# A change to a kernel

A Trainium2 kernel in raw Bass for eight cores. Each change is traced through the code before it is run; then its result is given, and at the end why.

## The inputs

From the reference program:

~~~python
kernel_name = 'mk_recurrent_d1_jaxref_1024_50e3e6'
def setup_inputs(seed: int = 0):
    np.random.seed(seed)
    _w = jnp.asarray
    def _L0_attn_setup():
        import jax, jax.numpy as jnp
        import numpy as np
        N_HEADS = 8
        HEAD_DIM = 128
        D_MODEL = N_HEADS * HEAD_DIM
        B, T = (4, 4096)
        FORGET_LB = 0.9
        RMS_EPS = 1e-06
        def _rmsnorm(x, w):
            var = jnp.mean(x * x, axis=-1, keepdims=True)
            return x * jax.lax.rsqrt(var + RMS_EPS) * w
        key = jax.random.key(seed)
        ks = jax.random.split(key, 4)
        x = jax.random.normal(ks[0], (B, T, D_MODEL), dtype=jnp.float32)
        norm_w = jnp.ones((D_MODEL,), dtype=jnp.float32)
        w_forget = jax.random.normal(ks[1], (D_MODEL, D_MODEL), dtype=jnp.float32) * 0.02
        w_input = jax.random.normal(ks[2], (D_MODEL, D_MODEL), dtype=jnp.float32) * 0.02
        w_output = jax.random.normal(ks[3], (D_MODEL, D_MODEL), dtype=jnp.float32) * 0.02
        return {'x': x, 'norm_w': norm_w, 'w_forget': w_forget, 'w_input': w_input, 'w_output': w_output}
    _L0_attn_in = _L0_attn_setup()
    def _L0_ffn_setup():
        import jax, jax.numpy as jnp
        import numpy as np
        H = 1024
        I = 4096
        E = 4
        LN_EPS = 1e-12
        def _layer_norm(x, gamma, beta, eps=LN_EPS):
            mu = jnp.mean(x, axis=-1, keepdims=True)
            var = jnp.mean(jnp.square(x - mu), axis=-1, keepdims=True)
            return (x - mu) * jax.lax.rsqrt(var + eps) * gamma + beta
        key = jax.random.key(seed)
        ks = jax.random.split(key, 8)
        B, S = (4, 512)
        scale = 0.02
        return {'hidden_states': jax.random.normal(ks[0], (B, S, H), jnp.float32), 'W_router': jax.random.normal(ks[1], (H, E), jnp.float32) * scale, 'W1': jax.random.normal(ks[2], (E, H, I), jnp.float32) * scale, 'b1': jax.random.normal(ks[3], (E, I), jnp.float32) * scale, 'Wo': jax.random.normal(ks[4], (I, H), jnp.float32) * scale, 'bo': jax.random.normal(ks[5], (H,), jnp.float32) * scale, 'ln_gamma': jnp.ones((H,), jnp.float32), 'ln_beta': jnp.zeros((H,), jnp.float32)}
    _L0_ffn_in = _L0_ffn_setup()
    _d = {
        "L0_attn_x": _L0_attn_in["x"],
        "L0_attn_norm_w": _L0_attn_in["norm_w"],
        "L0_attn_w_forget": _L0_attn_in["w_forget"],
        "L0_attn_w_input": _L0_attn_in["w_input"],
        "L0_attn_w_output": _L0_attn_in["w_output"],
        "L0_ffn_W_router": _L0_ffn_in["W_router"],
        "L0_ffn_W1": _L0_ffn_in["W1"],
        "L0_ffn_b1": _L0_ffn_in["b1"],
        "L0_ffn_Wo": _L0_ffn_in["Wo"],
        "L0_ffn_bo": _L0_ffn_in["bo"],
        "L0_ffn_ln_gamma": _L0_ffn_in["ln_gamma"],
        "L0_ffn_ln_beta": _L0_ffn_in["ln_beta"],
    }
    _x0 = _d["L0_attn_x"]
    _d["L0_attn_x"] = jax.random.normal(jax.random.fold_in(jax.random.key(seed), 1), (16, 2048, 1024), dtype=_x0.dtype)
    del _x0
    return _d
~~~

## The kernel

This version passes the check below. Parts that the changes do not touch are left out, as marked.

~~~python
import contextlib
import numpy as np
import concourse.bass as bass
import concourse.mybir as mybir
from concourse.bass_utils import run_bass_kernel_spmd
F32 = mybir.dt.float32
BF16 = mybir.dt.bfloat16
I32 = mybir.dt.int32
AF = mybir.ActivationFunctionType
OP = mybir.AluOpType
AX = mybir.AxisListType
D = 1024
KC = 8
T = 4096
TT = 512
NT = 8
SUB = 4
NB = 32
I_FF = 4096
IC = 32
E = 4
SL = 8
CH = 4
SW = 374
NSLOT = (T + E * (SW - 1)) // SW
SB = 3
XS = 128 * SB
NBK = SB * NSLOT
NR = 4
ROW = T + 384
ES = CH * 128
EPS1 = 1e-5
EPS2 = 1e-6
# ... lines 34 to 44 stand in the diff
SUMS_FROM = {2: 5, 3: 11, 4: 16, 5: 23, 6: 28, 7: 35}
PE_AT = {q: [] for q in range(NT * KC)}
SUMS_AT = {3: [(1, 0), (1, 1)], 4: [(1, 2), (1, 3)]}
STAT_AT, ROOT_AT, XR_AT, XN_AT = {2: 1}, {5: 1}, {3: [(1, 0)], 4: [(1, 1)]}, {6: (1, 0), 7: (1, 1)}
# ... lines 49 to 56 left out
    XR_AT[_q + 5], XR_AT[_q + 6] = [(_t, 0)], [(_t, 1)]
    XN_AT[_q + 7], XN_AT[_q + 8] = (_t, 0), (_t, 1)
    PE_AT[_q + 13].append(("R", _t))
for _t in range(1, NT):
# ... lines 61 to 67 stand in the diff
        tr["T", 0, k] = len(tr)
    for step, which in (("F", "f"), ("O", "o")):
        for i in range(16):
            pjn[step, i] = len(pjn)
        for q in range(EARLY):
            pjn[which, q] = len(pjn)
    for q in range(EARLY, NT * KC):
        pjn["f", q] = len(pjn)
        pjn["o", q] = len(pjn)
    for q in range(NT * KC):
        if q >= KC:
            tr["Y", q // KC - 1, q % KC] = len(tr)
        for what in PE_AT[q]:
            if what[0] == "T":
# ... lines 82 to 92 stand in the diff
def build_core():
    nc = bass.Bass("TRN2", target_bir_lowering=False)
    xin = nc.dram_tensor("x", [T, D], F32, kind="ExternalInput").ap()
    wf = nc.dram_tensor("wf", [D, D], F32, kind="ExternalInput").ap()
# ... lines 97 to 99 left out
    wr = nc.dram_tensor("wr", [D, E], F32, kind="ExternalInput").ap()
    w1 = nc.dram_tensor("w1", [E, D, I_FF], F32, kind="ExternalInput").ap()
    b1 = nc.dram_tensor("b1", [E, I_FF], F32, kind="ExternalInput").ap()
# ... lines 103 to 107 left out
    xnr = nc.dram_tensor("xnr", [T, D], BF16, kind="Internal").ap()
    ysr = nc.dram_tensor("ysr", [T, D], BF16, kind="Internal").ap()
    inter = nc.dram_tensor("inter", [NT, 128, IC, TT], BF16, kind="Internal").ap()
    at_ = {"c": OFF_C}
    def place(name, shape, dt, off):
        return nc.alloc_sbuf_tensor_at(name, shape, dt, offset=off)
# ... lines 114 to 119 left out
    ident_bf = cst("ident_bf", [128, 128], BF16)
# ... lines 121 to 129 left out
    b1cm = cst("b1cm", [128, E * IC], F32)
    b1sel = cst("b1sel", [128, NSLOT * IC], F32)
# ... lines 132 to 135 left out
    lg_all = cst("lg_all", [128, NB * E], F32)
    jvec = cst("jvec", [128, NSLOT], F32)
    idx_s = cst("idx_s", [128, NBK], I32)
    assert at_["c"] >= OFF_C + 8 * KB
    idx_u = cst("idx_u", [128, NB], I32)
    eoff_i = cst("eoff_i", [128, NSLOT], I32)
    start_i = cst("start_i", [128, NSLOT], I32)
    sm = cst("sm", [128, 256], F32)
    vs_bf = [cst("vs_bf0", [128, TT], BF16), cst("vs_bf1", [128, TT], BF16)]
    uts = cst("uts", [128, 32], F32)
    xr = [place("xr0", [128, SUB * D], BF16, OFF_W1), place("xr1", [128, SUB * D], BF16, OFF_W1 + 8 * KB)]
    xn = place("xn", [128, SUB * D], BF16, OFF_W1 + 16 * KB)
    junk = place("junk", [128, D], BF16, OFF_W1 + 24 * KB)
    junk2 = place("junk2", [128, D], BF16, OFF_W1 + 26 * KB)
# ... lines 150 to 156 stand in the diff
    xrT = [place("xrT%d" % i, [128, KC * TT], BF16, OFF_XT + 32 * KB + 8 * KB * i) for i in range(4)]
    wi_nat = place("wi_nat", [128, KC * D], BF16, OFF_XT + 48 * KB)
    r_slot = place("r_slot", [128, NB * 2 * NBK], BF16, OFF_XT + 64 * KB)
    r_unit = place("r_unit", [128, NB * 2 * NB], BF16, OFF_XT + 70 * KB)
    f_sb = [place("f_sb%d" % i, [128, TT], F32, OFF_ST + 2 * KB * i) for i in range(4)]
    o_sb = [place("o_sb%d" % i, [128, TT], F32, OFF_ST + 8 * KB + 2 * KB * i) for i in range(4)]
    u_sb = [place("u_sb%d" % i, [128, TT], F32, OFF_ST + 16 * KB + 2 * KB * i) for i in range(2)]
    s_sb = [place("s_sb%d" % i, [128, TT], F32, OFF_ST + 20 * KB + 2 * KB * i) for i in range(2)]
    wow_nat = place("wow_nat", [128, KC * D], BF16, OFF_W1 + 48 * KB)
    ytm = [place("ytm%d" % h, [128, SUB * TT], BF16, OFF_XT + 74 * KB + 4 * KB * h) for h in range(2)]
    hidx = place("hidx", [128, KC * 128], F32, OFF_ST + 16 * KB)
    wf_nat = place("wf_nat", [128, KC * D], BF16, OFF_LO)
    work = place("work", [128, 512], F32, OFF_ST + 24 * KB)
    bias_step = place("bias_step", [128, NSLOT * IC], F32, OFF_XT + 82 * KB)
    yfm = [place("yfm0", [128, KC * TT], BF16, OFF_LO), place("yfm1", [128, KC * TT], BF16, OFF_LO + 8 * KB)]
    w1k = [[place("w1_%d_%d" % (b, k), [128, E * ES], BF16, OFF_W1 + 32 * KB * b + 4 * KB * k) for k in range(KC)]
           for b in range(2)]
    xT = place("xT", [128, NSLOT * KC * XS], BF16, OFF_XT)
# ... lines 175 to 190 left out
    with es:
        bank = [es.enter_context(nc.psum_tensor("bank%d" % i, [128, TT], F32)) for i in range(8)]
        pj = bank[0:3]
        vb = bank[3:5]
        tr = [bank[5].bitcast(BF16), bank[6].bitcast(BF16)]
        wt = [bank[i].bitcast(BF16) for i in range(3)]
        vl = bank[7]
        def sem(name):
            return es.enter_context(nc.semaphore(name))
        d_x = [sem("d_x0"), sem("d_x1")]
        d_wr, d_wi = sem("d_wr"), sem("d_wi")
        d_wf, d_wo = [sem("d_wf0"), sem("d_wf1")], [sem("d_wo0"), sem("d_wo1")]
        d_cst, d_rep = sem("d_cst"), sem("d_rep")
        d_xn, d_y = sem("d_xn"), [sem("d_y0"), sem("d_y1")]
        d_g = [sem("d_g%d" % i) for i in range(XG)]
        d_w1 = [sem("d_w1a"), sem("d_w1b")]
        d_st = [sem("d_st%d" % i) for i in range(NR)]
        d_wos = [sem("d_wos%d" % i) for i in range(8)]
# ... lines 209 to 218 stand in the diff
        tr_R, tr_F = [sem("tr_R0"), sem("tr_R1")], [sem("tr_F0"), sem("tr_F1")]
        vl_R, vl_F = sem("vl_R"), sem("vl_F")
        pj_R, pj_F = [sem("pj_R%d" % i) for i in range(3)], [sem("pj_F%d" % i) for i in range(3)]
        vb_R, vb_F = [sem("vb_R0"), sem("vb_R1")], [sem("vb_F0"), sem("vb_F1")]
        cs_R, wv_R = sem("cs_R"), sem("wv_R")
        w_R, w_F = [sem("w_R%d" % i) for i in range(NWB)], [sem("w_F%d" % i) for i in range(NWB)]
        u_R = sem("u_R")
        TR, VL, PJ = counts()
        def nth(n, of):
            return n // of + 1
        def g_of(s, ch, j):
            if s == 0 and ch < FC:
# ... lines 231 to 236 stand in the diff
            return 16 * sum(row(c) == r for c in range(rows))
        with nc.Block() as block:
            @block.sync
            def _(sy):
# ... lines 241 to 247 left out
                def store_xn(t):
                    sy.wait_ge(v_norm, t + 1)
                    sy.dma_start(
                        out=xnr[t * TT:(t + 1) * TT, :].rearrange("(s p) d -> p s d", p=128),
                        in_=xn[:, :].rearrange("p (s d) -> p s d", s=SUB),
                    ).then_inc(d_xn, 16)
                def store_y(t, h):
                    for i in (4 * h + 2, 4 * h + 3):
                        n = TR["Y", t, i]
                        sy.wait_ge(tr_F[n % 2], nth(n, 2))
# ... lines 258 to 266 left out
                for i in range(13, 16):
                    n = PJ["O", i]
                    sy.wait_ge(pj_R[n % 3], nth(n, 3))
# ... lines 270 to 284 left out
                for c in range(IC):
                    last = g_of(c // CH, c % CH, NSLOT - 1)
                    sy.wait_ge(w_F[last % NWB], nth(last, NWB))
# ... lines 288 to 295 left out
                    if c == 30:
                        free = g_of(SL - 1, CH - 1, 2)
                        sy.wait_ge(w_R[free % NWB], nth(free, NWB))
# ... lines 299 to 301 left out
                for r in range(NR):
                    sy.wait_ge(d_st[r], stored(r, IC))
                sy.dma_start(out=it[0][1][:, 12 * TT:16 * TT], in_=inter[0, :, 28:32, :]).then_inc(d_it[0][1], 16)
                sy.wait_ge(w_R[(NG1 - 1) % NWB], nth(NG1 - 1, NWB))
                for dst, src in ((bo_rep, bo), (gam_rep, gam), (bet_rep, bet)):
                    sy.dma_start(out=dst[:, :], in_=src[:].rearrange("(o d) -> o d", o=1).broadcast_to([128, D])).then_inc(d_rep, 16)
# ... lines 308 to 312 left out
                sy.wait_ge(d_out[0], 16 * (NB // 2))
                sy.wait_ge(d_out[1], 16 * (NB // 2))
            @block.gpsimd
            def _(g):
# ... lines 317 to 321 left out
                g.iota(jvec[:, :], [[1, NSLOT]], channel_multiplier=0, allow_small_or_imprecise_dtypes=True)
                g.memset(wvp[:, :], 0.0)
                g.drain().then_inc(g_prep, 1)
# ... lines 325 to 334 left out
                def fmax(n):
                    gf = PJ["f", n]
                    g.wait_ge(pj_F[gf % 3], nth(gf, 3))
                    g.tensor_scalar(f_sb[n % 4][:, :], f_sb[n % 4][:, :], 2.0, FORGET_LB, OP.min, OP.max).then_inc(g_fmax, 1)
                def gather(b):
# ... lines 340 to 352 stand in the diff
                        in_=w1[:, k * 128:(k + 1) * 128, s * ES:(s + 1) * ES].rearrange("e p i -> p e i"),
                    ).then_inc(d_w1[s % 2], 16)
# ... lines 355 to 362 stand in the diff
                        g.wait_ge(d_xn, 16 * NT)
                        load_w1(0)
                    if n >= 60:
                        gather(2 * (n - 60))
# ... lines 367 to 379 stand in the diff
                    load_w1(s)
                for q in range(8):
                    if q % 4 == 0:
                        last = g_of(SL - 2 + q // 4, CH - 1, NSLOT - 1)
                        g.wait_ge(w_R[last % NWB], nth(last, NWB))
# ... lines 385 to 388 left out
                def gather_unit(n):
# ... lines 390 to 392 left out
                    off = bass.IndirectOffsetOnAxis(ap=idx_u[:, n:n + 1], axis=0)
                    g.indirect_dma_start(out=xnu[b][:, :], out_offset=None, in_=xnr[:, :], in_offset=off).then_inc(d_gu[b], 16)
                    g.indirect_dma_start(out=yu[b][:, :], out_offset=None, in_=ysr[:, :], in_offset=off).then_inc(d_gu[b], 16)
                    g.indirect_dma_start(out=xu[b][:, :], out_offset=None, in_=xin[:, :], in_offset=off).then_inc(d_gu[b], 16)
                def unit(n):
# ... lines 398 to 401 left out
                    g.tensor_tensor(xnb[n % 2][:, :], xnu[b][:, :], bo_rep[:, :], OP.add).then_inc(g_xnb, 1)
                    g.tensor_tensor(yu[b][:, :], yu[b][:, :], xnu[b][:, :], OP.add).then_inc(g_su, 1)
# ... lines 404 to 407 left out
                for h in range(2):
                    g.wait_ge(d_y[h], 16 * NT)
# ... lines 410 to 412 left out
                for r in range(NR):
                    g.wait_ge(d_st[r], stored(r, IC))
# ... lines 415 to 423 left out
                g.wait_ge(d_out[0], 16 * (NB // 2))
                g.wait_ge(d_out[1], 16 * (NB // 2))
            @block.tensor
            def _(te):
                def fill_tr(n):
                    if n >= 2:
                        te.wait_ge(tr_F[n % 2], n // 2)
# ... lines 431 to 433 left out
                def emptied_tr(last):
                    te.wait_ge(tr_F[last % 2], nth(last, 2))
                    te.wait_ge(tr_F[(last - 1) % 2], nth(last - 1, 2))
                def fill_vl(step):
                    if VL[step] >= 1:
                        te.wait_ge(vl_F, VL[step])
                def do_T(t, k):
# ... lines 441 to 443 left out
                    for sub in range(SUB):
                        ins = te.transpose(tr[n % 2][:, sub * 128:(sub + 1) * 128],
                                           xr[t % 2][:, sub * D + k * 128:sub * D + (k + 1) * 128], ident_bf[:, :])
                    ins.then_inc(tr_R[n % 2], 1)
                def do_R(t):
# ... lines 449 to 452 left out
                    for sub in range(SUB):
                        for k in range(KC):
                            ins = te.matmul(vl[:, sub * E:(sub + 1) * E],
                                            xrT[t % 4][:, k * TT + sub * 128:k * TT + (sub + 1) * 128],
                                            wr_bf[:, k * E:(k + 1) * E], start=(k == 0), stop=(k == KC - 1))
                    ins.then_inc(vl_R, 1)
                def do_wT(step, nat, landed):
                    for h in range(2):
                        te.wait_ge(landed[h], 16)
                        for k in range(KC):
                            n = PJ[step, KC * h + k]
                            fill_pj(n)
                            for i in range(4):
                                j = 4 * h + i
                                ins = te.transpose(wt[n % 3][:, i * 128:(i + 1) * 128],
                                                   nat[:, j * D + k * 128:j * D + (k + 1) * 128], ident_bf[:, :])
                            ins.then_inc(pj_R[n % 3], 1)
# ... lines 470 to 473 left out
                def do_W():
                    te.wait_ge(d_wi, 16)
                    for k in range(KC):
                        for h in range(KC):
                            ins = te.matmul(vb[1][:, k * KC + h:k * KC + h + 1],
                                            wi_nat[:, h * D + k * 128:h * D + (k + 1) * 128], ones_bf[:, 0:1],
                                            start=True, stop=True)
                    ins.then_inc(wv_R, 1)
                def do_V(t):
# ... lines 483 to 487 left out
                    for k in range(KC):
                        ins = te.matmul(vl[:, :], wvp[:, k * 128:(k + 1) * 128], xrT[t % 4][:, k * TT:(k + 1) * TT],
                                        start=(k == 0), stop=(k == KC - 1))
                    ins.then_inc(vl_R, 1)
                def do_Y(t, i):
                    h, sub = i // 4, i % 4
                    te.wait_ge(v_y, KC * t + 4 * (h + 1))
                    n = TR["Y", t, i]
                    fill_tr(n)
                    for j in range(4):
                        c = 4 * h + j
                        ins = te.transpose(tr[n % 2][:, j * 128:(j + 1) * 128],
                                           yfm[t % 2][:, c * TT + sub * 128:c * TT + (sub + 1) * 128], ident_bf[:, :])
                    ins.then_inc(tr_R[n % 2], 1)
                def do_S(i):
                    fill_vl(("S", i))
                    if i == 1:
                        te.wait_ge(v_oh, 1)
# ... lines 506 to 517 stand in the diff
                    fill_pj(n)
                    for k in range(KC):
                        ins = te.matmul(pj[n % 3][:, :], wT[:, k * D + c * 128:k * D + (c + 1) * 128],
                                        xrT[t % 4][:, k * TT:(k + 1) * TT], start=(k == 0), stop=(k == KC - 1))
                    ins.then_inc(pj_R[n % 3], 1)
                def heads(q):
                    t, c = q // KC, q % KC
                    if c == 0:
                        te.wait_ge(vl_F, VL["V", t] + 1)
# ... lines 527 to 530 left out
                def others(q):
                    for what in PE_AT[q]:
                        if what[0] == "T":
                            do_T(what[1], what[2])
                        elif what[0] == "R":
# ... lines 536 to 546 left out
                for i in range(13, 16):
                    te.wait_ge(pj_F[PJ["F", i] % 3], nth(PJ["F", i], 3))
# ... lines 549 to 551 left out
                for i in range(13, 16):
                    te.wait_ge(pj_F[PJ["O", i] % 3], nth(PJ["O", i], 3))
# ... lines 554 to 560 left out
                for q in range(EARLY, NT * KC):
# ... lines 562 to 569 left out
                    if q >= 57:
                        for j in range(2 * (q - 57), 2 * (q - 57) + 2):
                            r = te.alloc_register("expert%d" % j)
                            te.reg_load(r, eoff_i[0:1, j:j + 1])
# ... lines 574 to 580 stand in the diff
                        w = min(128, SW - 128 * h)
# ... lines 582 to 588 stand in the diff
                    if n >= NWB:
                        te.wait_ge(w_F[n % NWB], n // NWB)
                    elif n >= 4:
                        te.wait_ge(vb_F[n - 4], NT * KC // 2)
                    elif n == 3:
                        te.wait_ge(vl_F, len(VL))
# ... lines 595 to 601 left out
                    for k in range(KC):
                        ins = te.matmul(bank[W1BANKS[n % NWB]][:, 0:SW], w1k[s % 2][k][:, bass.ds(v, 128)],
                                        xT[:, (j * KC + k) * XS:(j * KC + k) * XS + SW],
                                        start=(k == 0), stop=(k == KC - 1))
                        te.free_register(bass.RegisterHandle(name=ins.ins.ins[1].regref, engine=te.engine))
                    ins.then_inc(w_R[n % NWB], 1)
                    for r in held:
# ... lines 609 to 615 stand in the diff
                te.wait_ge(d_w1[0], 128)
                for j in range(NSLOT):
                    for i in range(max(FC, SB)):
                        if i < SB and j + 1 < NSLOT:
                            do_G(j + 1, i)
                        if i == 0:
                            emptied_tr(TR["G", SB * j + SB - 1, 1])
                        if i < FC:
                            first(0, i, j)
# ... lines 625 to 630 stand in the diff
                    for j in range(NSLOT):
                        first(c // CH, c % CH, j)
                for i in range(NWB):
                    last = NG1 - 1 - i
                    te.wait_ge(w_F[last % NWB], nth(last, NWB))
                emptied_tr(len(TR) - 1)
                def second(u, c, half, b):
                    return te.matmul(bank[2 * (u % 4) + half][:, :],
                                     it[b][c // 16][:, (c % 16) * TT + (u % 4) * 128:(c % 16) * TT + (u % 4) * 128 + 128],
                                     wo_sb[c // 16][:, (c % 16) * D + half * TT:(c % 16) * D + (half + 1) * TT],
                                     start=(c == 0), stop=(c == IC - 1))
                te.wait_ge(d_it[0][0], 16)
                for c in range(IC):
# ... lines 644 to 647 left out
                    for u in range(4):
                        second(u, c, 0, 0)
                        ins = second(u, c, 1, 0)
                        if c == IC - 1:
                            ins.then_inc(u_R, 1)
                for u in range(4, NB):
# ... lines 654 to 658 left out
                    for c in range(IC):
                        second(u, c, 0, t % 2)
                        ins = second(u, c, 1, t % 2)
                    ins.then_inc(u_R, 1)
            def gelu(sc, s, ch, j):
# ... lines 664 to 672 left out
                sc.wait_ge(w_R[n % NWB], nth(n, NWB))
                ins = sc.activation(st[row(c)][:, bass.ds(v, SW)], bank[W1BANKS[n % NWB]][:, 0:SW], AF.Gelu,
                                    bias=b1sel[:, j * IC + c:j * IC + c + 1])
                ins.then_inc(w_F[n % NWB], 1)
# ... lines 677 to 680 left out
            def _(sc):
# ... lines 682 to 698 left out
                def ev_T(t, k):
                    n = TR["T", t, k]
                    sc.wait_ge(tr_R[n % 2], nth(n, 2))
                    sc.copy(xrT[t % 4][:, k * TT:(k + 1) * TT], tr[n % 2][:, 0:TT]).then_inc(tr_F[n % 2], 1)
                def ev_wT(step, dst):
                    for i in range(1, 16, 2):
                        n = PJ[step, i]
                        h, k = i // KC, i % KC
                        sc.wait_ge(pj_R[n % 3], nth(n, 3))
                        sc.activation(dst[:, k * D + h * TT:k * D + (h + 1) * TT], wt[n % 3][:, 0:TT], AF.Identity,
                                      scale=norw_cm[:, k:k + 1]).then_inc(pj_F[n % 3], 1)
                def ev_R(t):
                    sc.wait_ge(vl_R, VL["R", t] + 1)
                    sc.copy(lg_all[:, t * SUB * E:(t + 1) * SUB * E], vl[:, 0:SUB * E]).then_inc(vl_F, 1)
                def ev_V(t):
                    sc.wait_ge(vl_R, VL["V", t] + 1)
                    sc.copy(vs_bf[t % 2][:, :], vl[:, :]).then_inc(vl_F, 1)
                def ev_Y(t, i):
# ... lines 717 to 720 left out
                    sc.wait_ge(tr_R[n % 2], nth(n, 2))
                    sc.copy(ytm[h][:, sub * TT:(sub + 1) * TT], tr[n % 2][:, 0:TT]).then_inc(tr_F[n % 2], 1)
                def gate(q, which, dst):
                    n = PJ[which, q]
                    sc.wait_ge(pj_R[n % 3], nth(n, 3))
                    if q >= 4 and which == "f":
                        sc.wait_ge(v_y, q - 3)
                    sc.activation(dst[q % 4][:, :], pj[n % 3][:, :], AF.Sigmoid).then_inc(pj_F[n % 3], 1)
# ... lines 729 to 754 left out
                for q in range(NT * KC):
# ... lines 756 to 761 left out
                def ev_G(j, h, half):
                    n = TR["G", SB * j + h, half]
                    if j == 12 and h == 0:
                        for i in range(2):
                            sc.wait_ge(d_y[i], 16 * NT)
                    sc.wait_ge(tr_R[n % 2], nth(n, 2))
                    w = min(128, SW - 128 * h)
                    sc.copy(xT[:, j * KC * XS:(j + 1) * KC * XS].rearrange("p (k n) -> p k n", k=KC)
                            [:, 4 * half:4 * half + 4, h * 128:h * 128 + w],
                            tr[n % 2][:, 0:TT].rearrange("p (k n) -> p k n", k=4)[:, :, 0:w]).then_inc(tr_F[n % 2], 1)
# ... lines 772 to 781 stand in the diff
                    if j == 0:
                        for i in range(KC):
                            ev_Y(NT - 1, i)
                for c in range(FC, IC):
                    for j in range(NSLOT):
                        gelu(sc, c // CH, c % CH, j)
                for n in range(NB):
# ... lines 789 to 793 left out
            def _(v):
# ... lines 795 to 806 left out
                def make_xr(t, half):
                    q = stt[t % 2]
                    if half == 0:
# ... lines 810 to 812 left out
                        if t >= 2:
                            for k in (KC - 2, KC - 1):
                                last = TR["T", t - 2, k]
                                v.wait_ge(tr_R[last % 2], nth(last, 2))
# ... lines 817 to 830 left out
                def ev_wT(step, dst):
                    for i in range(0, 16, 2):
                        n = PJ[step, i]
                        h, k = i // KC, i % KC
                        v.wait_ge(pj_R[n % 3], nth(n, 3))
                        v.tensor_scalar(dst[:, k * D + h * TT:k * D + (h + 1) * TT], wt[n % 3][:, 0:TT],
                                        norw_cm[:, k:k + 1], None, OP.mult).then_inc(pj_F[n % 3], 1)
                def do_chunk(n):
                    t, c = n // KC, n % KC
                    go = PJ["o", n]
                    v.wait_ge(vb_R[n % 2], nth(n, 2))
                    v.wait_ge(g_fmax, n + 1)
                    v.scalar_tensor_tensor(u_sb[n % 2][:, :], f_sb[n % 4][:, :], 1.0, vb[n % 2][:, :],
                                           OP.subtract, OP.mult).then_inc(vb_F[n % 2], 1)
# ... lines 845 to 848 left out
                    v.wait_ge(pj_F[go % 3], nth(go, 3))
                    if t >= 2 and c == 0:
                        for i in (KC - 2, KC - 1):
                            last = TR["Y", t - 2, i]
                            v.wait_ge(tr_R[last % 2], nth(last, 2))
                    v.tensor_copy(carry[:, c:c + 1], s_sb[n % 2][:, TT - 1:TT])
                    v.tensor_tensor(yfm[t % 2][:, c * TT:(c + 1) * TT], o_sb[n % 4][:, :], s_sb[n % 2][:, :],
                                    OP.mult).then_inc(v_y, 1)
# ... lines 857 to 864 left out
                def sort1():
                    lg = lg_all[:, :].rearrange("p (b e) -> p b e", e=E)
                    mx = sm[:, 0:NB]
                    v.wait_ge(vl_F, VL["R", NT - 1] + 1)
# ... lines 869 to 871 left out
                    ge = [sm[:, 32 + 32 * e:64 + 32 * e] for e in range(E)]
# ... lines 873 to 890 left out
                    v.drain().then_inc(v_oh, 1)
                oh = sm[:, 32:160]
                lo, pos, spos = sm[:, 160:192], sm[:, 208:240], sm[:, 0:32]
                end, cnt, need = sm[:, 192:196], sm[:, 196:200], sm[:, 200:204]
                cs, sh, dsh = uts[:, 0:4], uts[:, 4:8], uts[:, 8:12]
                lo_bf, hi_bf = dig_bf[:, 0:NB], dig_bf[:, NB:2 * NB]
                pre, tot, cum, one = [work[:, 128 * i:128 * (i + 1)] for i in range(4)]
                slot = work[:, 0:32]
                eo, stv, gap, hi = [work[:, 128 + 32 * i:160 + 32 * i] for i in range(4)]
                eo, stv, gap = eo[:, 0:NSLOT], stv[:, 0:NSLOT], gap[:, 0:NSLOT]
                ge = [work[:, 256 + 32 * e:256 + 32 * e + NSLOT] for e in range(E)]
                def sort2():
                    v.wait_ge(vl_R, VL["S", 1] + 1)
# ... lines 904 to 906 left out
                    v.drain().then_inc(vl_F, 1)
# ... lines 908 to 914 left out
                    v.tensor_tensor(cnt[:, 1:4], end[:, 1:4], end[:, 0:3], OP.subtract)
                    v.tensor_tensor(pre, pre, tot, OP.subtract)
                    v.drain()
                def sort3():
                    v.tensor_scalar(need, cnt, SW / 2 - 0.5, 1.0 / SW, OP.add, OP.mult)
                    v.tensor_tensor(pre, pre, oh, OP.mult)
                    v.drain()
                    v.tensor_scalar(need, need, ROUND, None, OP.add)
                    v.tensor_reduce(pos, pre.rearrange("p (e b) -> p b e", e=E), AX.X, OP.add)
                    v.drain()
                    v.tensor_scalar(need, need, ROUND, None, OP.subtract)
                    v.drain()
                    v.tensor_tensor_scan(cs, one[:, 0:4], need, 0.0, OP.mult, OP.add)
                    v.drain()
                    v.tensor_scalar(sh[:, 0:1], end[:, 0:1], 0.0, None, OP.mult)
# ... lines 930 to 936 stand in the diff
                    v.tensor_scalar(spos, oh[:, 32:64], sh[:, 1:2], None, OP.mult)
                    v.drain()
                    v.tensor_tensor(eo, eo, ge[2], OP.add)
                    v.tensor_scalar(stv, ge[0], dsh[:, 0:1], None, OP.mult)
                    v.scalar_tensor_tensor(spos, oh[:, 64:96], sh[:, 2:3], spos, OP.mult, OP.add)
                    v.drain()
                    v.tensor_scalar(eoff_i[:, :], eo, float(ES), None, OP.mult)
                    v.scalar_tensor_tensor(stv, ge[1], dsh[:, 1:2], stv, OP.mult, OP.add)
                    v.scalar_tensor_tensor(spos, oh[:, 96:128], sh[:, 3:4], spos, OP.mult, OP.add)
                    v.drain()
                    v.scalar_tensor_tensor(stv, ge[2], dsh[:, 2:3], stv, OP.mult, OP.add)
                    v.tensor_tensor(spos, spos, pos, OP.add)
                    v.drain()
                    v.scalar_tensor_tensor(stv, jvec[:, :], float(SW), stv, OP.mult, OP.subtract)
                    v.drain()
                    v.tensor_scalar(gap, stv, -1.0, float(T), OP.mult, OP.add)
# ... lines 953 to 958 left out
                def whole(to, of, by):
                    v.tensor_scalar(to, of, 0.5 - by / 2, 1.0 / by, OP.add, OP.mult)
                    v.drain()
                    v.tensor_scalar(to, to, ROUND, None, OP.add)
                    v.drain()
                    v.tensor_scalar(to, to, ROUND, None, OP.subtract)
                    v.drain()
                def slot_digits():
                    whole(slot, spos, SW)
                    v.scalar_tensor_tensor(spos, slot, -float(SW), spos, OP.mult, OP.add)
                    v.drain()
                    whole(hi, spos, 128)
                    v.scalar_tensor_tensor(lo, hi, -128.0, spos, OP.mult, OP.add)
                    v.scalar_tensor_tensor(hi, slot, float(SB), hi, OP.mult, OP.add)
                    v.drain()
                    v.tensor_copy(hi_bf, hi)
                    v.tensor_copy(lo_bf, lo)
                    v.drain()
                def digits(of):
                    whole(hi, of, 128)
                    v.scalar_tensor_tensor(lo, hi, -128.0, of, OP.mult, OP.add)
                    v.tensor_copy(hi_bf, hi)
                    v.drain()
                    v.tensor_copy(lo_bf, lo)
                    v.drain()
                def places():
                    v.tensor_tensor(oh_lo[:, :].rearrange("p (b m) -> p b m", b=NB),
                                    iota_bf[:, :].rearrange("p (o m) -> p o m", o=1).broadcast_to([128, NB, 128]),
                                    lo_bf.rearrange("p (b o) -> p b o", o=1).broadcast_to([128, NB, 128]), OP.is_equal)
                    v.drain()
                def blocks(rt, nh):
                    r3 = rt[:, :].rearrange("p (b m) -> p b m", b=NB)
                    v.tensor_tensor(r3[:, :, 0:nh],
                                    iota_bf[:, 0:nh].rearrange("p (o m) -> p o m", o=1).broadcast_to([128, NB, nh]),
                                    hi_bf.rearrange("p (b o) -> p b o", o=1).broadcast_to([128, NB, nh]), OP.is_equal)
                    v.drain()
                    v.tensor_scalar(r3[:, :, nh:2 * nh], r3[:, :, 0:nh], pidx[:, :], None, OP.mult)
                    v.drain()
# ... lines 997 to 1007 stand in the diff
                def sort6():
# ... lines 1009 to 1036 stand in the diff
                v.tensor_scalar(ident_f[:, :], iota_f[:, :], pidx[:, :], None, OP.is_equal)
                v.tensor_scalar(tri_bf[:, :], iota_f[:, :], pidx[:, :], None, OP.is_gt)
                v.tensor_scalar(sel_bf[:, :], hidx[:, :], pidx[:, :], -1.0, OP.is_equal, OP.mult)
                v.drain().then_inc(v_cst, 1)
                stat(0)
# ... lines 1042 to 1044 left out
                v.tensor_copy(b1cm[:, :], vb[0][:, 0:128])
# ... lines 1046 to 1051 left out
                v.wait_ge(wv_R, 1)
                v.tensor_tensor(wvp[:, :].rearrange("p (k m) -> p k m", k=KC)[:, :, 0:KC],
                                vb[1][:, 0:KC * KC].rearrange("p (k h) -> p k h", k=KC),
                                norw_cm[:, :].rearrange("p (k o) -> p k o", o=1).broadcast_to([128, KC, KC]), OP.mult)
# ... lines 1056 to 1064 stand in the diff
                            v.wait_ge(d_y[i], 16 * NT)
                    v.wait_ge(tr_R[n % 2], nth(n, 2))
                    w = min(128, SW - 128 * h)
                    v.tensor_copy(xT[:, j * KC * XS:(j + 1) * KC * XS].rearrange("p (k n) -> p k n", k=KC)
                                  [:, 0:4, h * 128:h * 128 + w],
                                  tr[n % 2][:, 0:TT].rearrange("p (k n) -> p k n", k=4)[:, :, 0:w]).then_inc(tr_F[n % 2], 1)
                for r in range(NR):
                    v.wait_ge(d_st[r], stored(r, IC))
                v.wait_ge(d_rep, 48)
                mv = uts[:, 12:14]
                def front(n):
                    b = n % 2
                    v.wait_ge(u_R, n + 1)
                    v.wait_ge(g_xnb, n + 1)
                    for half in range(2):
                        v.tensor_tensor(yv[b][:, half * TT:(half + 1) * TT], bank[2 * (n % 4) + half][:, :],
                                        xnb[b][:, half * TT:(half + 1) * TT], OP.add)
# ... lines 1082 to 1100 left out
                def back(n):
                    b = n % 2
                    v.wait_ge(a_g, n + 1)
                    v.wait_ge(g_su, n + 1)
                    v.tensor_tensor(yu[n % NU][:, :], yu[n % NU][:, :], gz[b][:, :], OP.mult)
                    v.drain()
                    v.tensor_tensor(zv[b][:, :], xu[n % NU][:, :], yu[n % NU][:, :], OP.add).then_inc(v_o, 1)
# ... lines 1108 to 1144 left out
~~~

## The check

Each version is built for the chip and then run in the instruction-level simulator with its race detector on. The run must end, and the outputs must be finite and agree with the reference within bounds. A version can fail by a data race, a semaphore race, a deadlock, NaN or inf, wrong values, a read of memory that it has not written, or a refusal by the build. The simulator fills memory that was never written with NaN and refuses most reads of bytes that still belong to an earlier tile.

## Change 1, to the kernel above

~~~diff
--- before.py
+++ after.py
@@ -34,11 +34,13 @@
 EPS3 = 1e-12
 FORGET_LB = 0.9
 ROUND = 12582912.0
-XG = 12
+XG = 14
+XE = 6
 NU = 4
 KB = 1024
 OFF_C, OFF_W1, OFF_XT, OFF_ST, OFF_LO = 17 * KB, 31 * KB, 95 * KB, 179 * KB, 206 * KB
 W1BANKS = [0, 1, 2, 7, 3, 4]
+ROWS_AT = {9: 3, 13: 4, 16: 5, 19: 0, 22: 1, 25: 2, 28: 6, 31: 7}
 FC = 3
 NWB = len(W1BANKS)
 EARLY = 4
@@ -61,7 +63,8 @@
     PE_AT[8 * _t - 1].append(("V", _t))
 PE_AT[51].append(("S", 1))
 PE_AT[58].append(("S", 2))
-SORT_AT = {49: 1, 52: 2, 53: 3, 54: 4, 55: 5, 56: 6, 59: 7, 60: 8, 61: 9}
+SORT_AT = {49: 1, 52: 2, 53: 3, 54: 4, 55: 5, 56: 6, 59: 7}
+BIAS_AT = {55: 0, 56: 1, 57: 2, 58: 3}
 def counts():
     tr, vl, pjn = {}, {("R", 0): 0, ("V", 0): 1}, {}
     for k in range(KC):
@@ -82,11 +85,12 @@
                 tr[what] = len(tr)
             else:
                 vl[what] = len(vl)
-    vl["S", 3] = len(vl)
     for b in range(NBK):
         if b == 2 * SB:
             for i in range(KC):
                 tr["Y", NT - 1, i] = len(tr)
+        if b == 4 * SB:
+            tr["S", 3] = len(tr)
         for i in range(2):
             tr["G", b, i] = len(tr)
     return tr, vl, pjn
@@ -150,7 +154,8 @@
     b1nat = place("b1nat", [128, 128], F32, OFF_W1 + 28 * KB)
     nornat = place("nornat", [KC, 128], F32, OFF_W1 + 29 * KB)
     x_buf = [place("x_a", [128, SUB * D], F32, OFF_W1 + 32 * KB), place("x_b", [128, SUB * D], F32, OFF_W1 + 48 * KB)]
-    xg = [place("xg%d" % i, [128, D], BF16, OFF_W1 + 32 * KB + 2 * KB * i) for i in range(XG)]
+    xg = [place("xg%d" % i, [128, D], BF16, OFF_W1 + 32 * KB + 2 * KB * i if i < XE else OFF_LO + 2 * KB * (i - XE))
+          for i in range(XG)]
     oh_lo = place("oh_lo", [128, NB * 128], BF16, OFF_W1 + 56 * KB)
     wfT = place("wfT", [128, KC * D], BF16, OFF_XT)
     woT = place("woT", [128, KC * D], BF16, OFF_XT + 16 * KB)
@@ -209,10 +214,10 @@
         d_it = [[sem("d_itA0"), sem("d_itB0")], [sem("d_itA1"), sem("d_itB1")]]
         d_gu = [sem("d_gu%d" % i) for i in range(NU)]
         d_out = [sem("d_out0"), sem("d_out1")]
-        g_prep, g_fmax, g_xnb, g_su = sem("g_prep"), sem("g_fmax"), sem("g_xnb"), sem("g_su")
+        g_prep, g_fmax, g_xnb, g_su, g_b1 = sem("g_prep"), sem("g_fmax"), sem("g_xnb"), sem("g_su"), sem("g_b1")
         v_cst, v_norm, v_y, v_wv = sem("v_cst"), sem("v_norm"), sem("v_y"), sem("v_wv")
         v_var, v_xr, v_rms = sem("v_var"), sem("v_xr"), sem("v_rms")
-        v_oh, v_idx, v_b1 = sem("v_oh"), sem("v_idx"), sem("v_b1")
+        v_oh, v_idx, v_ge = sem("v_oh"), sem("v_idx"), sem("v_ge")
         v_uF, v_z, v_o = sem("v_uF"), sem("v_z"), sem("v_o")
         v_pos, v_cm = sem("v_pos"), sem("v_cm")
         a_acc, a_root, a_g, a_rms = sem("a_acc"), sem("a_root"), sem("a_g"), sem("a_rms")
@@ -231,6 +236,8 @@
                 return FC * j + ch
             return (s * CH + ch) * NSLOT + j
         NG1 = SL * CH * NSLOT
+        def xb(b):
+            return (b, 1) if b < XE else (XE + (b - XE) % (XG - XE), (b - XE) // (XG - XE) + 1)
         def row(c):
             return c if c < NR else (c - 1) % 3
         def stored(r, rows):
@@ -340,13 +347,18 @@
                     if b == 0:
                         g.wait_ge(v_idx, 1)
                         g.wait_ge(d_xn, 16 * NT)
-                    if b >= XG:
-                        last = TR["G", b - XG, 1]
-                        g.wait_ge(tr_R[last % 2], nth(last, 2))
+                    if XE <= b:
+                        i = (b - XE) // 2
+                        if b >= XG:
+                            ends = [TR["G", b - (XG - XE), 1]]
+                        else:
+                            ends = [TR["Y", NT - 2 + i // 2, 4 * (i % 2) + 2], TR["Y", NT - 2 + i // 2, 4 * (i % 2) + 3]]
+                        for last in ends:
+                            g.wait_ge(tr_R[last % 2], nth(last, 2))
                     g.indirect_dma_start(
-                        out=xg[b % XG][:, :], out_offset=None, in_=xnr[:, :],
+                        out=xg[xb(b)[0]][:, :], out_offset=None, in_=xnr[:, :],
                         in_offset=bass.IndirectOffsetOnAxis(ap=idx_s[:, b:b + 1], axis=0),
-                    ).then_inc(d_g[b % XG], 16)
+                    ).then_inc(d_g[xb(b)[0]], 16)
                 def load_rows(s, k):
                     g.dma_start(
                         out=w1k[s % 2][k][:, :].rearrange("p (e i) -> p e i", e=E),
@@ -355,8 +367,31 @@
                 def load_w1(s):
                     for k in range(KC):
                         load_rows(s, k)
+                def bias(e):
+                    b3 = b1sel[:, :].rearrange("p (j c) -> p j c", j=NSLOT)
+                    db = bias_step[:, :].rearrange("p (j c) -> p j c", j=NSLOT)
+                    d1 = work[:, 448:448 + IC]
+                    first_ = b1cm[:, 0:IC].rearrange("p (o c) -> p o c", o=1).broadcast_to([128, NSLOT, IC])
+                    if e == 0:
+                        g.wait_ge(v_ge, 1)
+                        g.tensor_tensor(b3, first_, first_, OP.max)
+                        g.drain()
+                    else:
+                        past = work[:, 224 + 32 * e:224 + 32 * e + NSLOT]
+                        g.tensor_tensor(d1, b1cm[:, e * IC:(e + 1) * IC], b1cm[:, (e - 1) * IC:e * IC], OP.subtract)
+                        g.drain()
+                        g.tensor_tensor(db, d1.rearrange("p (o c) -> p o c", o=1).broadcast_to([128, NSLOT, IC]),
+                                        past.rearrange("p (j o) -> p j o", o=1).broadcast_to([128, NSLOT, IC]), OP.mult)
+                        g.drain()
+                        g.tensor_tensor(b3, b3, db, OP.add)
+                        if e < E - 1:
+                            g.drain()
+                        else:
+                            g.drain().then_inc(g_b1, 1)
                 for n in range(NT * KC):
                     fmax(n)
+                    if n in BIAS_AT:
+                        bias(BIAS_AT[n])
                     if n == 47:
                         last = TR["T", NT - 1, KC - 1]
                         g.wait_ge(tr_R[last % 2], nth(last, 2))
@@ -367,13 +402,15 @@
                         gather(2 * (n - 60) + 1)
                 for b in range(8, NBK):
                     gather(b)
-                load_rows(1, 6)
-                load_rows(1, 7)
-                for k in (3, 4, 5, 0, 1, 2):
-                    b = NBK - XG + (2 * k + XG - (NBK - XG) % XG) % XG + 1
-                    last = TR["G", b, 1]
-                    g.wait_ge(tr_R[last % 2], nth(last, 2))
-                    load_rows(1, k)
+                    if b in ROWS_AT:
+                        k = ROWS_AT[b]
+                        if k < 3:
+                            last = TR["G", 2 * k + 1, 1]
+                            g.wait_ge(tr_R[last % 2], nth(last, 2))
+                        elif k == 6:
+                            last = TR["S", 3]
+                            g.wait_ge(tr_R[last % 2], nth(last, 2))
+                        load_rows(1, k)
                 for s in range(2, SL):
                     last = g_of(s - 2, CH - 1, NSLOT - 1)
                     g.wait_ge(w_R[last % NWB], nth(last, NWB))
@@ -506,12 +543,19 @@
                         te.matmul(vl[:, 0:128], tri_bf[:, :], oh_lo[:, 0:128], start=True, stop=True)
                         ins = te.matmul(vl[:, 128:256], ones_bf[:, :], oh_lo[:, 0:128], start=True, stop=True)
                     else:
-                        te.wait_ge(v_pos, i - 1)
-                        of, nh = (r_slot, NBK) if i == 2 else (r_unit, NB)
+                        te.wait_ge(v_pos, 1)
                         for b in range(NB):
-                            ins = te.matmul(vl[:, 0:2 * nh], oh_lo[:, b * 128:(b + 1) * 128],
-                                            of[:, b * 2 * nh:(b + 1) * 2 * nh], start=(b == 0), stop=(b == NB - 1))
+                            ins = te.matmul(vl[:, 0:2 * NBK], oh_lo[:, b * 128:(b + 1) * 128],
+                                            r_slot[:, b * 2 * NBK:(b + 1) * 2 * NBK], start=(b == 0), stop=(b == NB - 1))
                     ins.then_inc(vl_R, 1)
+                def do_S3():
+                    n = TR["S", 3]
+                    te.wait_ge(v_pos, 2)
+                    fill_tr(n)
+                    for b in range(NB):
+                        ins = te.matmul(bank[5 + n % 2][:, 0:2 * NB], oh_lo[:, b * 128:(b + 1) * 128],
+                                        r_unit[:, b * 2 * NB:(b + 1) * 2 * NB], start=(b == 0), stop=(b == NB - 1))
+                    ins.then_inc(tr_R[n % 2], 1)
                 def proj(q, which, wT):
                     t, c = q // KC, q % KC
                     n = PJ[which, q]
@@ -574,7 +618,7 @@
                             er.append(r)
                 def do_G(j, h):
                     b = SB * j + h
-                    te.wait_ge(d_g[b % XG], 16 * (b // XG + 1))
+                    te.wait_ge(d_g[xb(b)[0]], 16 * xb(b)[1])
                     for kq in range(2):
                         n = TR["G", b, kq]
                         fill_tr(n)
@@ -582,7 +626,7 @@
                         for q in range(4):
                             k = 4 * kq + q
                             ins = te.transpose(tr[n % 2][:, q * 128:q * 128 + w],
-                                               xg[b % XG][0:w, k * 128:(k + 1) * 128], ident_bf[0:w, 0:w])
+                                               xg[xb(b)[0]][0:w, k * 128:(k + 1) * 128], ident_bf[0:w, 0:w])
                         ins.then_inc(tr_R[n % 2], 1)
                 def first(s, ch, j):
                     n = g_of(s, ch, j)
@@ -609,7 +653,6 @@
                         te.free_register(r)
                 for h in range(SB):
                     do_G(0, h)
-                do_S(3)
                 for i in range(3):
                     last = len(PJ) - 1 - i
                     te.wait_ge(pj_F[last % 3], nth(last, 3))
@@ -625,6 +668,8 @@
                     if j == 0:
                         for i in range(KC):
                             do_Y(NT - 1, i)
+                    if j == 2:
+                        do_S3()
                 for c in range(FC, IC):
                     if c % CH == 0:
                         te.wait_ge(d_w1[c // CH % 2], 128 * (c // CH // 2 + 1))
@@ -772,10 +817,12 @@
                 for h in range(SB):
                     for half in range(2):
                         ev_G(0, h, half)
-                sc.wait_ge(v_b1, 1)
+                sc.wait_ge(g_b1, 1)
                 for j in range(NSLOT):
                     for i in range(max(FC, SB)):
                         if i < SB and j + 1 < NSLOT:
+                            if j + 1 < 4:
+                                ev_G(j + 1, i, 0)
                             ev_G(j + 1, i, 1)
                         if i < FC:
                             gelu(sc, 0, i, j)
@@ -930,7 +977,7 @@
                     v.scalar_tensor_tensor(sh[:, 1:4], cs[:, 0:3], float(SW), end[:, 0:3], OP.mult, OP.subtract)
                     for e in range(E):
                         v.tensor_scalar(ge[e], jvec[:, :], cs[:, e:e + 1], None, OP.is_ge)
-                    v.drain()
+                    v.drain().then_inc(v_ge, 1)
                 def sort4():
                     v.tensor_tensor(dsh[:, 0:3], sh[:, 1:4], sh[:, 0:3], OP.subtract)
                     v.tensor_tensor(eo, ge[0], ge[1], OP.add)
@@ -997,11 +1044,11 @@
                     v.tensor_tensor(r3[:, :, 0:nh], r3[:, :, 0:nh],
                                     iota_bf[:, 0:NB].rearrange("p (b o) -> p b o", o=1).broadcast_to([128, NB, nh]), OP.mult)
                     v.drain().then_inc(v_pos, 1)
-                def ids(dst, nh):
-                    v.tensor_copy(pre[:, 0:nh], vl[:, nh:2 * nh])
-                    v.drain()
-                    v.scalar_tensor_tensor(dst, vl[:, 0:nh], 128.0, pre[:, 0:nh], OP.mult, OP.add)
-                    v.drain().then_inc(vl_F, 1)
+                def ids(dst, nh, of, emptied):
+                    v.tensor_copy(pre[:, 0:nh], of[:, nh:2 * nh])
+                    v.drain()
+                    v.scalar_tensor_tensor(dst, of[:, 0:nh], 128.0, pre[:, 0:nh], OP.mult, OP.add)
+                    v.drain().then_inc(emptied, 1)
                 def sort5():
                     slot_digits()
                     places()
@@ -1009,28 +1056,13 @@
                     blocks(r_slot, NBK)
                 def sort7():
                     v.wait_ge(vl_R, VL["S", 2] + 1)
-                    ids(idx_s[:, :], NBK)
+                    ids(idx_s[:, :], NBK, vl, vl_F)
                     v.drain().then_inc(v_idx, 1)
+                def sort8():
                     digits(pos)
                     places()
-                def sort8():
                     blocks(r_unit, NB)
-                def sort9():
-                    b3 = b1sel[:, :].rearrange("p (j c) -> p j c", j=NSLOT)
-                    db = bias_step[:, :].rearrange("p (j c) -> p j c", j=NSLOT)
-                    d1 = one[:, 0:IC]
-                    v.tensor_tensor(b3, b1cm[:, 0:IC].rearrange("p (o c) -> p o c", o=1).broadcast_to([128, NSLOT, IC]),
-                                    b1cm[:, 0:IC].rearrange("p (o c) -> p o c", o=1).broadcast_to([128, NSLOT, IC]), OP.max)
-                    for e in range(1, E):
-                        v.drain()
-                        v.tensor_tensor(d1, b1cm[:, e * IC:(e + 1) * IC], b1cm[:, (e - 1) * IC:e * IC], OP.subtract)
-                        v.drain()
-                        v.tensor_tensor(db, d1.rearrange("p (o c) -> p o c", o=1).broadcast_to([128, NSLOT, IC]),
-                                        ge[e - 1].rearrange("p (j o) -> p j o", o=1).broadcast_to([128, NSLOT, IC]), OP.mult)
-                        v.drain()
-                        v.tensor_tensor(b3, b3, db, OP.add)
-                    v.drain().then_inc(v_b1, 1)
-                sort_part = {1: sort1, 2: sort2, 3: sort3, 4: sort4, 5: sort5, 6: sort6, 7: sort7, 8: sort8, 9: sort9}
+                sort_part = {1: sort1, 2: sort2, 3: sort3, 4: sort4, 5: sort5, 6: sort6, 7: sort7}
                 v.wait_ge(g_prep, 1)
                 v.tensor_copy(iota_bf[:, :], iota_f[:, :])
                 v.tensor_scalar(ident_bf[:, :], iota_f[:, :], pidx[:, :], None, OP.is_equal)
@@ -1056,9 +1088,11 @@
                 v.drain().then_inc(v_wv, 1)
                 for n in range(NT * KC):
                     do_chunk(n)
-                v.wait_ge(vl_R, VL["S", 3] + 1)
-                ids(idx_u[:, :], NB)
-                for b in range(SB, NBK):
+                sort8()
+                n3 = TR["S", 3]
+                v.wait_ge(tr_R[n3 % 2], nth(n3, 2))
+                ids(idx_u[:, :], NB, bank[5 + n3 % 2], tr_F[n3 % 2])
+                for b in range(4 * SB, NBK):
                     n, j, h = TR["G", b, 0], b // SB, b % SB
                     if b == 12 * SB:
                         for i in range(2):
~~~

### Trace

1. The diff, hunk by hunk.
 - Constants: `XG` 12→14, `XE = 6`, `ROWS_AT`.
 - `SORT_AT` loses 8 and 9; `BIAS_AT` is added.
 - `counts`: `("S",3)` moves from `vl` to `tr`, before G block 12.
 - `xg`: 0–5 stay at OFF_W1+32 KB; 6–13 move to OFF_LO, over `yfm`.
 - Semaphores: `g_b1`, `v_ge` and two more `d_g` are added; `v_b1` goes.
 - `xb(b)` gives buffer and use count.
 - `gather`: new waits.
 - `bias(e)` on gpsimd writes `b1sel`, `bias_step`, `work[448:480]`.
 - `load_rows(1,k)` is interleaved with the gathers.
 - `do_S3` uses bank 5 or 6.
 - `do_G` uses `xb`; `do_S(3)` is dropped; `do_S3` comes after j == 2.
 - Scalar waits `g_b1` and evacuates both halves for slots 1–3.
 - `sort3` signals `v_ge`; `ids` takes a bank and a semaphore; sort8 runs after chunk 63; vector's G loop starts at 12.

2. Numbers. NSLOT = 5588 // 374 = 14 and NBK = 42. `xb`: b=0..5 → (b,1); b=6 → (6,1); b=13 → (13,1); b=14 → (6,2); b=41 → 35%8=3, so (9,5). Buffer 9 serves 9, 17, 25, 33, 41, which is five uses, and `do_G` waits for 80. All names index below 14.

3. Does a gather overwrite `yfm` while it is read? A chunk of `yfm` is 1 KB and an `xg` is 2 KB.
 - b=6,7 cover yfm0 chunks 0–3, with i=0: waits for Y(6,2) and Y(6,3), the last readers of half h=0.
 - b=8,9: i=1, Y(6,6) and Y(6,7), chunks 4–7.
 - b=10,11: Y(7,2), Y(7,3). b=12,13: Y(7,6), Y(7,7).

 `do_Y(t,i)` reads `c = 4*h + j`, so the halves match. Earlier subs finish earlier because, by the Trainium skill's TensorE page, matmuls complete in program order. Both parities of `tr_R` are waited on. For b≥14 the wait is G(b−8,1), the previous user. Vector's writes to `yfm` precede those transposes through `v_y`.

4. Can those waits deadlock? b=6,7 are issued after `fmax(63)` and wait for Y(6,·), which the PE runs at q=58,59. Y(7,·) is run after do_G(1), which needs only b=0..5, gathered without these waits. b=12 is needed by do_G(4,0) in trip j=3, after Y(7). b=14 needs G(6,1) in trip j=1. No cycle appears.

5. The w1 rows. `w1k[1][k]` lies at 32+4k KB in OFF_W1. k=0,1,2 cover xg pairs (0,1), (2,3), (4,5); the wait is `TR["G", 2*k+1, 1]`, the last reader of each pair. k=3,4,5 cover 44–56 KB, free of `xg` now; the old `xg` 6–11 wrote there under the same gather(0) waits, and gpsimd has passed those by b=9. k=6,7 cover `oh_lo` (56–64 KB): k=6 waits for S3, k=7 follows it on gpsimd. All eight k occur once, so `d_w1[1]` reaches 128.

6. Order of `tr`. In `counts`, Y(7) precedes G6 and S3 precedes G12. On the PE, trip j=0 does G3–5 then Y(7); j=2 does G9–11 then S3; j=3 starts with G12. They agree. S3 at x puts G(12,0) at x+1 and G(12,1) at x+2; every later half keeps one parity. Scalar evacuates G(0..11) both halves, vector S3 and half 0 from 12, scalar half 1. `fill_tr` orders successive fills of a bank, so `tr_F` increments from different engines cannot swap.

7. Does anything stall around S3? G(12,1) waits for S3's `tr_F`, which vector gives after `ids`; vector waits only for `tr_R` of S3. S3 needs `v_pos` 2, from `blocks(r_unit, NB)` after chunk 63. Vector needs nothing later there. Closed.

8. S3 itself: 64 fp32 columns in a 2 KB bank, one accumulation with `start=(b == 0)`. `ids` reads one PSUM input per instruction. The bank is filled again only after the drain's increment. `vl` now has no S3, and `te.wait_ge(vl_F, len(VL))` before bank 7 shrinks with it, so no missing increment is awaited.

9. Is `idx_u` written before `gather_unit` reads it? Its own wait is left out. The tail's `d_st` waits follow gelus of slots j≥4, whose matmuls wait for vector's half-0 evacuations, issued after the drained `ids`. That chain orders it for the gathers behind those waits; for earlier ones gpsimd's `w_R` waits ahead of `load_w1(s)`, on matmuls of slot 13, do.

10. `bias`. `work[224+32e]` is the old `ge[e-1]` (e=1 → 256). `v_ge` sits on the drain after the four `ge` writes. `work[448:480]` is the old `one[:,0:32]` moved by 64 columns; printed later vector parts use `work` 0–255 and read `ge`, so they do not write these. Drains separate each dependent pair, including the reuse of `d1` and `db`. Operands are SBUF fp32 on the same partitions, so no other Q7 core's data is read, and none is in PSUM. Would gpsimd at n=55 block vector at 53? Vector needs g_fmax = 54, already given.

11. `bias_step` is at XT+82 KB. Slot 13 is at 78–84 KB: vector's half 0 covers 78–81, scalar's half 1 covers 81–84. Scalar has waited on `g_b1`. No conflict with vector. `r_unit` (70–74 KB) falls under slots 11 and 12, written only after transposes that follow S3.

12. The removed `v_b1` wait also told scalar that vector had reached about chunk 61. What depended on it? `start_i`, computed in sort4 (54): the gate for q=63 waits `v_y >= 60`, later in vector order with drains between. `st` placement and gelu's first lines are left out. Four rows of 8960 bytes appear to fit only from OFF_ST, so gelus would overwrite `o_sb` and `u_sb` of chunks 60–63. The old `v_b1` came at 61 and could not protect chunks 62 and 63 (row 2 at 17.5 KB meets both `u_sb`), so another wait must stand in the unprinted lines; it is not visible.

13. Under that placement, sort8 and `ids` write `work` at OFF_ST+24 KB, at row 2 elements from 3328. Gelus that can run before `ids` finishes are j≤2, ending below 3·374 = 1122. Slots that reach 3328 are j≥8, after vector's evacuations. Row 3, over `yfm0`, is used only by c=3, after every G transpose. Disjoint in time or address.

14. sort8's `digits(pos)` reads `sm[208:240]`, apart from `spos`, `lo` and `need`. `places` rewrites `oh_lo` after sort7 waited for S2. Fine.

15. Weighing. The new overlays, counts and orders all close. The riskiest new access is the gather into `yfm`, closed by the `ends` waits on Y. What remains is the ordering of early gelus after the loss of `v_b1`, whose lines are not printed. The forecast is a pass, a race there being the main alternative.

Verdict before the run: it passes the check (chance of passing: 77 in 100).

### Result

The version was refused by the build.

~~~text
AssertionError: tensor_tensor on nc.gpsimd: max with in0 dt.float32, in1 dt.float32 and out dt.float32 has no Pool-engine datapath: with a floating-point out the Pool engine runs only pow, or add, subtract and mult on floating-point inputs (neuron-cc: NCC_IBIR766 "the Pool engine only supports pow/add/subtract/mult for float TensorTensor", or NCC_IXCG966 / NCC_IXCG083 when in0 is a 32- or 64-bit integer); use nc.vector.tensor_tensor
  line 1168, in kernel: _NC_CACHE["nc"] = build_core()
  line 322, in build_core: @block.gpsimd
  line 394, in _: bias(BIAS_AT[n])
  line 377, in bias: g.tensor_tensor(b3, first_, first_, OP.max)
~~~

## Trying a fix

The message names `bias(0)`, reached when `BIAS_AT` holds 55: `g.tensor_tensor(b3, first_, first_, OP.max)` has fp32 inputs and an fp32 output. For a float output the Pool engine's `tensor_tensor` runs only pow, add, subtract and mult. The max was legal in `sort9` on vector; the change moved it to gpsimd unchanged. Step 10 checked operands, partitions and drains, but not the operation.

Both inputs are `first_`, so max only copies expert 0's 32 biases into each of the 14 slots. A repair can supply that broadcast copy on gpsimd, keeping the bias work off vector. `tensor_copy` does it with one input. The other `tensor_tensor` calls in `bias` use subtract, mult and add, which the message allows; `fmax` uses `tensor_scalar`, in the version that passed.

~~~diff
--- before.py
+++ after.py
@@ -375,5 +375,5 @@
                     if e == 0:
                         g.wait_ge(v_ge, 1)
-                        g.tensor_tensor(b3, first_, first_, OP.max)
+                        g.tensor_copy(b3, first_)
                         g.drain()
                     else:
~~~

The copy writes the same 448 fp32 values per partition as the max, on the same engine, after `v_ge` and before the same drain. No count, address or wait moves. The build should go past this line. The risk is a fault hidden behind the refusal, above all early gelus over `o_sb` and `u_sb` without `v_b1`. The old wait could not cover chunks 62 and 63 either, so another wait likely stands there. Chance of passing: 80 in 100.

The patched version failed with a data race.

~~~text
RaceCondition: Single-core race (core 0)
WRITE(st2_143) without proper synchronization with prior op READ(u_sb0_111) which is DVE instruction #453, but this WRITE is only synchronized with DVE instructions through #448.
Prior Instruction I-24887 : DVE TensorScalarPtr out=[dt.float32@s_sb0_113_set:[[512, 128], [1, 512]]] in=[dt.float32@f_sb2_105_set:[[512, 128], [1, 512]], dt.float32@carry_57_set+6:[[8, 128], [1, 1]], dt.float32@u_sb0_111_set:[[512, 128], [1, 512]]] op0=AluOpType.mult reverse0=False op1=AluOpType.add reverse1=False apply_transpose=False is_tensor_scalar_addr=False is_scalar_tensor_tensor=True is_tensor_tensor_scan=True negate_second_output=False 
[cut]
~~~

### A second try, on top of the first

The first fault is gone: the build passed and a race it hid shows. The prior READ, #453, uses `carry` column 6, `f_sb2` and `u_sb0`, which fits chunk 62 (62 % 8 = 6, 62 % 4 = 2). The WRITE to `st2`, likely the gelu of c=2 in slot 0, is ordered only behind vector's #448.

Before the change, `ev_G(1, 2, 1)` preceded that gelu. Its transpose G(5,1) followed G(5,0), whose fill needed vector's evacuation of G(4,0), made after `do_chunk(63)`. Now `ev_G(j + 1, i, 0)` gives slots 1 to 3 to scalar and vector starts at `4 * SB`, so that chain is cut; `g_b1` comes after chunk 58's `fmax`. Scalar must wait for all 64 chunks before its first gelu. `v_y` counts them, and one wait covers `f_sb`, `o_sb`, `u_sb` and `s_sb`.

~~~diff
--- before.py
+++ after.py
@@ -819,4 +819,5 @@
                         ev_G(0, h, half)
                 sc.wait_ge(g_b1, 1)
+                sc.wait_ge(v_y, NT * KC)
                 for j in range(NSLOT):
                     for i in range(max(FC, SB)):
~~~

Count 64 of `v_y` comes from the last product of chunk 63, behind #453 and every other chunk read. It needs only scalar's gates, `fmax(63)` and projections, all issued before this wait, so no cycle appears. Scalar keeps evacuating slots 1 to 3. `sort8` still overlaps early gelus, but those end below element 1122 and `work` meets row 2 from 3328. Another order lost with vector's evacuations is the remaining risk. Chance of passing: 80 in 100.

The patched version passed the check.

The pass confirms both patches together: `g.tensor_copy` keeps the bias on gpsimd, and the `v_y` wait cures the race. It was not run on a chip. The first forecast's "another wait likely stands there" guessed at left-out lines, and wrongly. "Must wait … before its first gelu" is too strong: the reported race concerns `st2`. The patch also holds the first two gelus of slot 0 and the evacuations of slot 1, which that race does not require. "It needs only" omits chunk 63's `vb_R` wait.

## Why change 1 failed

The deciding rule comes from the build's message: the Pool engine has no floating-point `tensor_tensor` max. In the passing kernel this broadcast copy ran on the Vector engine, and that protected it.

The second fault has its own rule. A write over a buffer must be ordered behind its last read, and a wait that only happened to supply that order cannot move without a replacement. Before the change, vector's evacuations of the early slots held scalar's row 2 gelus behind chunk 63. Neither `v_b1` nor `g_b1` covers the last chunks; the full count of `v_y` does.

On a chip the refused version has no program, so the `tensor_tensor` fault reaches none.

On a chip. The build refuses this version, so no program exists and nothing reaches a chip.

The trace in hindsight. Step 10 went wrong. It passed `bias` with "Operands are SBUF fp32 on the same partitions" and "none is in PSUM". That tests memory, dtype and partitions, but not whether the engine has the operator; the trace never names `OP.max`. The printed Pool precedents did not cover it: `fmax` uses max in a `tensor_scalar`, and the printed gpsimd `tensor_tensor` lines only add.

Step 12 saw that early gelus could overwrite buffers of the last chunks, and even that row 2 meets both `u_sb`. It then closed the matter with "another wait must stand in the unprinted lines". That is false: the order stood in printed lines, in `fill_tr` together with vector's G loop after chunk 63, and the hunks with `if j + 1 < 4:` and `for b in range(4 * SB, NBK):` together removed it. The second run, in which the build passed, reported this race. Step 6 listed the new split of the evacuations, but no step asked what the old split had ordered. The patched version supplies that order with `sc.wait_ge(v_y, NT * KC)`.

To carry over. When a change moves a `tensor_tensor` from `v.` to `g.`, check each operator with its dtypes against what the Pool engine runs for that instruction: max on floating-point operands is refused, and a `tensor_scalar` max that builds there is no precedent. When it moves an evacuation to another engine, list what the old one ordered, and do not credit a missing wait to lines that cannot be seen.
